# A change to a kernel

A Trainium2 kernel in raw Bass. Each change is traced through the code before it is run; then its result is given, and at the end why.

## The inputs

The reference program's inputs, by name, type and shape:

~~~text
x: float32 [1, 128, 256]
ctx_768: float32 [1, 12544, 192]
L0_xattn_Wq: float32 [256, 256]
L0_xattn_bq: float32 [256]
L0_xattn_Wk: float32 [192, 256]
L0_xattn_bk: float32 [256]
L0_xattn_Wv: float32 [192, 256]
L0_xattn_bv: float32 [256]
L0_xattn_W1: float32 [256, 512]
L0_xattn_b1: float32 [512]
L0_xattn_W2: float32 [512, 256]
L0_xattn_b2: float32 [256]
L0_attn_c_attn_w: float32 [256, 768]
L0_attn_c_attn_b: float32 [768]
L0_attn_c_proj_w: float32 [256, 256]
L0_attn_c_proj_b: float32 [256]
L0_ffn_Wg: float32 [256, 8]
L0_ffn_bg: float32 [8]
L0_ffn_W1: float32 [8, 256, 1024]
L0_ffn_b1: float32 [8, 1024]
L0_ffn_W2: float32 [8, 1024, 256]
L0_ffn_b2: float32 [8, 256]
L1_xattn_Wq: float32 [256, 1024]
L1_xattn_Wk: float32 [192, 1024]
L1_xattn_Wv: float32 [192, 1024]
L1_xattn_Wo: float32 [1024, 256]
L1_xattn_bo: float32 [256]
L1_attn_W: float32 [256, 256]
L1_ffn_router_kernel_DE: float32 [256, 8]
L1_ffn_kernel_gating_EDF: float32 [8, 256, 512]
L1_ffn_kernel_up_EDF: float32 [8, 256, 512]
L1_ffn_kernel_down_EFD: float32 [8, 512, 256]
~~~

## The kernel

This version passes the check below. Parts that the changes do not touch are left out, as marked.

~~~python
from contextlib import ExitStack
import numpy as np
import concourse.bass as bass
from concourse import mybir
F32 = mybir.dt.float32
F16 = mybir.dt.float16
ALU = mybir.AluOpType
ACT = mybir.ActivationFunctionType
AX = mybir.AxisListType
P = 128
EPS = 1e-5
H = 16
VS = 32.0
# ... lines 14 to 17 left out
        self.engine, self.sem, self.n = engine, sem, 0
# ... lines 19 to 22 left out
def bc(ap, axis, shape):
    return ap.unsqueeze(axis).to_broadcast(shape)
def by_rows(region, a, n):
    return region[:, 0:a * n].rearrange("p (a n) -> p a n", a=a)
def perceiver_kernel(nc, d, out):
    _, N_TOK, D = d["x"].shape
    _, M, C = d["ctx_768"].shape
# ... lines 30 to 33 left out
    NT = M // P
# ... lines 35 to 40 left out
    CLEN = CH * P
    assert CLEN == MAXB * MAXC
    CB = C - P
    NF, NF1 = F0 // P, F1 // P
    with ExitStack() as ctx:
        def sb(name, shape, dt):
            return ctx.enter_context(nc.sbuf_tensor(name, shape, dt))
        def sem(name):
            return ctx.enter_context(nc.semaphore(name))
# ... lines 50 to 68 left out
        W = sb("W", [P, 15680], F32)
# ... lines 70 to 73 left out
        att = sb("att", [P, 1024], F32)
        ident = sb("ident", [P, P], F32)
# ... lines 76 to 78 left out
        by16 = sb("by16", [P, H], F32)
# ... lines 80 to 83 left out
        ps = ctx.enter_context(nc.psum_tensor("ps", [P, 8, 512], F32))
# ... lines 85 to 88 left out
        def dram(name, shape, dt=F16):
            return nc.dram_tensor(name, shape, dt, kind="Internal").ap()
# ... lines 91 to 109 left out
        constants, rows_blank, keys_const = sem("constants"), sem("rows_blank"), sem("keys_const")
# ... lines 111 to 119 left out
        max_scored, max_reduced, max_copied, max_merged, maxima_made, shift_made, shift_turned, rows_made = (
            sem(n) for n in ("max_scored", "max_reduced", "max_copied", "max_merged", "maxima_made", "shift_made",
                             "shift_turned", "rows_made"))
        late_scored, late_reduced = sem("late_scored"), sem("late_reduced")
        keys_summed, keys_hi, keys_low = (sem(n) for n in ("keys_summed", "keys_hi", "keys_low"))
# ... lines 125 to 131 stand in the diff
        low_placed = sem("low_placed")
        outT_made, outT_turned = sem("outT_made"), sem("outT_turned")
        tail_blank, cp_blank = sem("tail_blank"), sem("cp_blank")
        sa_centred, sa_exped, sa_turned, sa_copied = (
# ... lines 136 to 153 left out
        def row_select(name):
            return ident[0:8, BR[name]:BR[name] + 1].to_broadcast([8, P])
        class XA:
            pass
        L0, L1 = XA(), XA()
        L0.n, L0.dh, L0.hp, L0.inner = 0, 16, 8, 256
        L0.wq, L0.wk, L0.wv = W[:, 0:512], W[:, 512:1024], W[:, 1024:1536]
        L0.wk16 = wv16[:, :, 256:512]
        L0.wv_low = wv16[:, 3, 0:256], wv16[:, 3, 512:768]
        L0.running = W[:, 5568:7360].bitcast(F16).rearrange("p (h k) -> p h k", h=H // 4)
        L0.k_parts = [W[:, 9152 + 448 * n:9152 + 448 * (n + 1)].bitcast(F16) for n in range(6)]
        L0.copied = [p16_flat[:, n * CLEN:(n + 1) * CLEN] for n in range(3)]
        L0.dram = dram("keys0_hi", (256, M)), dram("keys0_low", (256, M))
        L0.apart, L0.shift_rows = 4, slice(96, 128)
        L1.n, L1.dh, L1.hp, L1.inner = 1, 64, 2, 1024
        L1.wq, L1.wk = stage[:, 0:2048], stage[:, 2048:4096]
        L1.wv, L1.wo = stage[:, 0:2048], stage[:, 2048:4096]
        L1.wv_low = wv16[:, 3, :], q_max[:, 0:1024]
        L1.wk16 = spare.rearrange("p (a n) -> p a n", a=4)
        L1.running = W[:, 8960:14336].bitcast(F16).rearrange("p (h k) -> p h k", h=H // 2)
        L1.k_parts = ([p16_flat[:, n * CLEN:(n + 1) * CLEN] for n in range(4)]
                      + [W[:, 14784 + 448 * n:14784 + 448 * (n + 1)].bitcast(F16) for n in range(2)])
        L1.copied = [r.bitcast(F16) for r in (att[:, 0:672], W[:, 7168:7840], W[:, 7840:8512])]
        L1.dram = dram("keys1_hi", (1024, M)), dram("keys1_low", (1024, M))
        L1.apart, L1.shift_rows = 1, slice(64, 96)
        L0.merge_after, L1.merge_after = 2, 1
        L0.low_after, L1.low_after = 1, 2
        for L in (L0, L1):
            L.nI = L.inner // P
            L.nB = NCH * L.nI
        L0.k0, L1.k0 = 0, L0.nB
        L0.ng, L1.ng = 1, 2
        for L in (L0, L1):
# ... lines 187 to 190 left out
        SECOND_SHIFT = 8
        L0.gw, L1.gw = 256, 512
        L1.vw, L1.per_bank = 2 * L1.dh + 2, 3
# ... lines 194 to 208 left out
        shift_hi, shift_pair = small[:, 176:184].bitcast(F16), small[:, 144:176]
# ... lines 210 to 239 left out
        TURNS = (turns_of0(), turns_of1())
# ... lines 241 to 258 left out
        for L in (L0, L1):
# ... lines 260 to 277 left out
        def part_stores(L, c, g=0):
            last = L.k0 + L.place[c, (g + 1) * (L.nI // L.ng) - 1]
            return [16 * ((last - n) // 3 + 1) for n in range(3)]
        def turn_left(L, i):
# ... lines 282 to 292 left out
            if is_direct(L, h):
                left = [(max_reduced, N_RED[L.n, n, h])]
                return left + [(max_copied, N_COP[L.n, n, h - L.apart])] if L is L1 else left
            return [(max_copied, N_COP[L.n, n, h])]
        KW0_HOMES = stage[:, 0:3584], W[:, 1536:5120]
        KW0 = [r[:, 1792 * k:1792 * (k + 1)].bitcast(F16).rearrange("p (s k) -> p s k", s=4)
               for r in KW0_HOMES for k in range(2)]
        p_whole = [r[:, 1024 * k:1024 * (k + 1)] for r in (p16_flat.bitcast(F32), W[:, 5568:7616]) for k in range(2)]
        VW0, G0 = L0.dh + 1, H // 2
# ... lines 302 to 305 left out
        v_in = [W[:, 11840 + n * VROW:11840 + (n + 1) * VROW] for n in range(3)]
        values_dram = dram("values0", (NCH, P, 2, VROW), F32)
        O0_BANK, T0_BANK = 6, 7
        PAIRS0 = NT // 2
        assert NT % 2 == 0
        late_keys = [W[:, CLEN // 2 * n:CLEN // 2 * (n + 1)].bitcast(F16) for n in range(3)]
        late_parts = W[:, 5120:5120 + G0 * 2 * NCH].rearrange("p (h c) -> p h c", h=G0)
# ... lines 313 to 323 left out
        def bank0(g, t):
            return t % 2 * 2 if g == 0 else t % 3 * 2
        def scored0(n):
            return n // NCH * NT + (n % NCH + 1) * CH
        KW1 = [[W[:, o:o + 3584].bitcast(F16).rearrange("p (h k) -> p h k", h=8) for o in (7168 * n, 7168 * n + 3584)]
               for n in range(2)]
        O1_BANK = 5
        def s_bank(i):
# ... lines 332 to 339 stand in the diff
        def p_split(part, b, j):
            o = (2 * part + b) * 1024 + j * 512
            return p16_flat[:, o:o + 512]
        E0_STAGE = stage[:, 0:2048], stage[:, 2048:4096]
        E0_VALUES = W[:, 11200:13248], W[:, 13248:15296]
        E0_KEYS = W[:, 0:2048], W[:, 2048:4096]
        E0_PROBS = W[:, 4096:6144], p16_flat.bitcast(F32)
        EXPERT0 = 2 * (E0_STAGE, E0_VALUES, E0_KEYS, E0_PROBS)
        F1W = 2 * F1
        def raw1(e, n):
            if e < 6:
                return (ctxT_a_hi, ctxT_a_lo, ctxT_b)[n][:, 2 * F1W * e:2 * F1W * (e + 1)].bitcast(F32)
            return W[:, F1W * (3 * (e - 6) + n):F1W * (3 * (e - 6) + n + 1)]
# ... lines 353 to 365 left out
        wa, wr = by_rows(W[:, 14336:14848], 2, D), by_rows(W[:, 14848:14864], 2, NE)
# ... lines 367 to 372 left out
        v_tok = att[:, 512:512 + D + 16]
# ... lines 374 to 396 left out
        def sync(sp):
            def load_blocks(s, region, src):
                a, n = src.shape[0] // P, src.shape[1]
                sp.dma_start(by_rows(region, a, n), src.rearrange("(a p) n -> p a n", p=P)).then_inc(s, 16)
            def load_split(s, region, src):
                n = src.shape[1]
                sp.dma_start(region[:, 0:n], src[0:P, :]).then_inc(s, 16)
                sp.dma_start(region[0:CB, n:2 * n], src[P:C, :]).then_inc(s, 16)
# ... lines 405 to 410 left out
            def store_keys(L, b):
                c, i = L.blocks[b]
                n = L.k0 + b
                rows, ks = slice(i * P, (i + 1) * P), slice(c * CLEN, (c + 1) * CLEN)
                sp.wait_ge(keys_hi, n + 1)
                sp.dma_start(L.dram[0][rows, ks], k_part(L, b, 0)).then_inc(st_hi[n % 3], 16)
                sp.wait_ge(keys_low, n + 1)
                sp.dma_start(L.dram[1][rows, ks], k_part(L, b, 1)).then_inc(st_low[n % 3], 16)
# ... lines 419 to 439 left out
            def load_values0(n):
# ... lines 441 to 443 left out
                if n >= 3:
                    sp.wait_ge(weighed, weighed0(n - 3))
                sp.dma_start(v_in[n % 3], values_dram[c, :, g, :]).then_inc(ld_val[n % 3], 16)
            def load_keys1(n):
                g, c = n // NCH, n % NCH
                wait_stores(L1, c, g)
                if n >= 2:
                    sp.wait_ge(scored, n_scored1((n - 2) // NCH, ((n - 2) % NCH + 1) * CH - 1, 1))
# ... lines 452 to 454 left out
                ks, rows = slice(c * CLEN, (c + 1) * CLEN), slice(g * 512, (g + 1) * 512)
# ... lines 456 to 521 left out
            sp.wait_ge(scored, 2 * NT)
            load_expert0(0)
            load_expert0(2)
            sp.wait_ge(weighed, NT)
# ... lines 526 to 555 left out
            for n in range(2, 2 * NCH):
                load_keys1(n)
                for e, u in LOADS1.get(n - NCH, ()):
                    sp.wait_ge(values_summed, NT + chunks_used(e) * CH)
                    load_part1(e, u)
            sp.wait_ge(scored, n_scored1(1, (NCH - 1) * CH - 1, 1))
# ... lines 562 to 564 left out
            sp.wait_ge(values_summed, 2 * NT)
# ... lines 566 to 570 left out
        def gpsimd(pool):
# ... lines 572 to 613 left out
            pool.tensor_scalar(bk_scaled, cols[:, bk:bk + 2], VS, None, ALU.mult).then_inc(bk_made, 1)
            pool.wait_ge(bk_made, 1)
            for g in range(2):
                pool.wait_ge(q_hi, g + 1)
                pool.tensor_tensor(q_two[:, g * 1024:(g + 1) * 1024].rearrange("p (h q) -> p h q", h=8),
                                   bc(q_rest[:, g, :], 1, [P, 8, P]), bc(head16[:, :], 2, [P, 8, P]),
                                   ALU.mult).then_inc(q_low, 1)
                pool.wait_ge(q_low, g + 1)
            hi, low, stack = (t.rearrange("p (g s n) -> p g s n", g=2, s=4) for t in (q_max, q_two, q_one))
            for i in range(4):
                rows = slice(32 * i, 32 * (i + 1))
# ... lines 625 to 668 left out
            for j in range(2):
                rows = slice(64 * j, 64 * (j + 1))
# ... lines 671 to 701 left out
        def tensor(pe):
            def mm(out_, lhsT, rhs, start, stop, **kw):
                return pe.matmul(out_, lhsT, rhs, start=start, stop=stop, **kw)
# ... lines 705 to 707 left out
            def turn_xn(k, bank):
                pe.wait_ge(ln_xn, k + 1)
                pe.transpose(ps[:, bank, 0:P], xn[:, 0:P], ident[:, :])
                pe.transpose(ps[:, bank, P:2 * P], xn[:, P:2 * P], ident[:, :]).then_inc(ln_turned, 1)
            def project_q(L):
                wq = by_rows(L.wq, 2, L.inner)
                pe.wait_ge(ld_w, PROJ_IN[L.n])
                pe.wait_ge(ln_made, 1 if L is L0 else 4)
# ... lines 716 to 738 left out
            def project_keys(L, b, slot):
# ... lines 740 to 754 left out
                for n, (k0, k1) in enumerate(banks):
                    rows = slice(n * CB, (n + 1) * CB)
# ... lines 757 to 774 left out
            def score_pair(L, c, h, slots):
                b = L.place[c, h // L.hp]
                pe.wait_ge(keys_hi, L.k0 + b + 1)
                for n in range(MAXB):
                    for j in range(2):
                        rows, hj = slice(64 * j, 64 * (j + 1)), h + j * L.apart
# ... lines 781 to 784 left out
            def first_pass(L):
                for i, (kind, n, h) in enumerate(TURNS[L.n]):
# ... lines 787 to 789 left out
                    if slot == 3 and BEFORE[L.n][i] is None:
                        pe.wait_ge(q_low, 4) if L is L1 else pe.wait_ge(q_hi, 2)
# ... lines 792 to 795 left out
                    elif kind == "keys":
                        if L is L0 and n == 0:
                            pe.wait_ge(ld_bias, COLS_IN)
                            pe.transpose(ps[:, 3, 0:P], col_in, ident[:, :]).then_inc(cols_turned, 1)
# ... lines 800 to 802 left out
                    elif is_direct(L, h):
                        if n == 0:
                            pe.wait_ge(q_hi, h // L.hp + 1 if L is L0 else 4)
                        if L is L1 and i == len(TURNS[1]) - 1:
                            pe.wait_ge(shift_made, 3)
                            pe.wait_ge(keys_low, L.k0 + L.nB - 1)
                            mm(ps[L.shift_rows, 0, 0:P], shift_pair, ident[:, :], True, True).then_inc(shift_turned, 1)
                        score_pair(L, n, h - L.apart, PAIR[L.n][i - 1:i + 1])
                if L is L0:
                    run_on(T0_BANK, 20)
                    pe.wait_ge(shift_made, 1)
                    pe.wait_ge(values0_out, 4 * NCH)
                    mm(ps[L.shift_rows, O0_BANK, 0:P], shift_pair, ident[:, :], True, True).then_inc(shift_turned, 1)
            def score0(g, t):
                i, n = g * NT + t, g * NCH + t // CH
                bank = bank0(g, t)
                if g and t == 2:
                    pe.wait_ge(late_reduced, len(LATE))
                elif i >= 2:
                    pe.wait_ge(exped, i - 1 if g == 0 or t < 2 else i - 2)
# ... lines 823 to 829 left out
            def weigh0(g, t):
                i, n = g * NT + t, g * NCH + t // CH
                pe.wait_ge(exped, i + 1)
# ... lines 833 to 841 left out
                if t % 2:
                    ins.then_inc(weighed, 1)
# ... lines 844 to 851 left out
            def attend0():
# ... lines 853 to 869 left out
                pe.wait_ge(shift_made, 2)
                mm(ps[L0.shift_rows, T0_BANK, 0:P], shift_pair, ident[:, :], True, True).then_inc(shift_turned, 1)
# ... lines 872 to 880 left out
                for k in range(4):
                    ins = pe.transpose(ps[:, T0_BANK, k * P:(k + 1) * P], att[:, 512 + k * P:512 + (k + 1) * P],
                                       ident[:, :])
                ins.then_inc(outT_turned, 1)
            def score1(g, t, j):
                i, n = (g * NT + t) * 2 + j, g * NCH + t // CH
                if i >= 3:
                    pe.wait_ge(low_made, i - 2)
# ... lines 889 to 896 left out
                    qs = slice((8 * g + hh) * P, (8 * g + hh + 1) * P)
                    o = s_bank(i)[:, k * P:(k + 1) * P]
                    mm(o, both[:, hh, own], q_one[:, qs], True, False)
                    ins = mm(o, hi[:, hh, own], q_two[:, qs], False, True)
# ... lines 901 to 917 stand in the diff
                    ins = mm(o[:, 0:L1.dh + 2], p_split(1, b, h // 4)[:, hh], v4[:, h, 0:L1.dh + 2], False,
                             t == NT - 1, **kw)
                ins.then_inc(weighed, 1)
            def attend1():
# ... lines 922 to 925 left out
                for i in range(2 * NT + 1):
                    g, t = i // NT, i % NT
                    if i < 2 * NT:
                        if i == 1:
# ... lines 930 to 947 stand in the diff
                    else:
                        pe.wait_ge(att_made, 2)
# ... lines 950 to 955 stand in the diff
            turn_xn(0, 6)
            project_q(L0)
            pe.wait_ge(ident16_made, 1)
# ... lines 959 to 962 left out
            for i in range(2):
                ins = pe.transpose(ps[:, 0, i * P:(i + 1) * P], att[:, i * P:(i + 1) * P], ident[:, :])
            ins.then_inc(step_pe, 1)
            def add_causal(r):
                mm(ps[:, 4 + r, :], ident[:, :], bc(causal[:, :], 1, [P, 4, P]), True, False, skip_group_check=True)
# ... lines 968 to 986 left out
            for bank, first in ((1, 0), (3, 2)):
# ... lines 988 to 997 left out
            for a in range(2):
                for j in range(2):
                    for r in range(4):
                        rows, n = slice(32 * r, 32 * (r + 1)), 2 * a + j
                        ins = mm(ps[:, 4 + r, n * P:(n + 1) * P], q_half[rows, j, a, :], kT[rows, a, :], False, True,
                                 skip_group_check=True)
# ... lines 1004 to 1065 left out
            for e in range(NE + 1):
                if e < NE:
                    hidden0(e)
                if e == 0:
                    pe.wait_ge(gate_made, 1)
                    pe.transpose(ps[0:8, 0, 0:P], g_w, ident[:, :]).then_inc(step_pe, 1)
# ... lines 1072 to 1086 left out
            for n, parts in enumerate(((4,), (5, 6), (7,))):
                pe.wait_ge(att_parts, n + 1)
# ... lines 1089 to 1111 left out
            pe.transpose(ps[:, 2, 0:P], mask, ident[:, :]).then_inc(step_pe, 1)
            pe.wait_ge(step_dve, D_KEPT)
            pe.transpose(ps[:, 5, 0:P], prob, ident[:, :]).then_inc(step_pe, 1)
# ... lines 1115 to 1169 left out
        def scalar(act):
            def exp(out_, in_, scale=1.0):
                return act.activation(out_, in_, ACT.Exp, scale=scale)
            def copy_xnT(k, bank):
                act.wait_ge(ln_turned, k + 1)
                act.copy(xnT[:, :, :], ps[:, bank, 0:2 * P].rearrange("p (a b) -> p a b", a=2)).then_inc(ln_made, 1)
# ... lines 1176 to 1181 left out
            def keys_out(L, b, slot):
# ... lines 1183 to 1193 left out
                else:
                    ins = act.copy(dst, src)
                ins.then_inc(keys_hi, 1)
            def copy_maxima(L, c, h, slot):
                banks = 2 if L is L0 else 3
                src = ps[:, 2 * slot:2 * slot + banks, 0:MAXC]
                act.wait_ge(max_scored, n_max(L, c, h if L is L0 else h + 1))
# ... lines 1201 to 1206 left out
                act.copy(dst.rearrange("p (n k) -> p n k", n=banks), src).then_inc(max_copied, 1)
            def values0_copy(c, u, slot):
                a, b = VPARTS[u]
                src = ps[:, 2 * slot, :].rearrange("p (g h c) -> p g h c", g=2, c=L0.dh)
# ... lines 1211 to 1214 left out
                act.copy(dst[:, :, :, 0:L0.dh], src[:, :, 0:(b - a) * G0, :]).then_inc(values0_out, 1)
            def first_pass(L):
                for i, (kind, n, h) in enumerate(TURNS[L.n]):
                    if kind == "ab":
# ... lines 1219 to 1221 left out
                        act.copy(ctxT_a_hi[:, n * CLEN:(n + 1) * CLEN],
                                 ps[:, i % 4 * 2, :].bitcast(F16)[:, 0:CLEN]).then_inc(hi_out, 1)
                    elif kind == "keys":
                        if L is L0 and n == 0:
                            act.wait_ge(cols_turned, 1)
                            act.copy(cols[:, :], ps[:, 3, 0:P]).then_inc(cols_made, 1)
                            act.wait_ge(bk_made, 1)
                        keys_out(L, n, PAIR[L.n][i])
# ... lines 1230 to 1235 stand in the diff
            def attend0():
                first_pass(L0)
                load_exp_table()
                for g in range(2):
                    for t in range(NT):
                        i, bank = g * NT + t, bank0(g, t)
                        act.wait_ge(scored, i + 1)
                        if i >= 4:
                            act.wait_ge(weighed, i // 2 - 1)
                        exp(p_whole[i % 4].rearrange("p (b k) -> p b k", b=2), ps[:, bank:bank + 2, :],
# ... lines 1246 to 1259 stand in the diff
                            act.copy(v_tile(i)[:, :, 0:L1.dh],
                                     v_bank(i).rearrange("p (h c) -> p h c", h=8)).then_inc(values_hi_act, 1)
                        for j in range(2):
                            bank = s_bank(2 * i + j)
                            act.wait_ge(scored, n_scored1(g, t, j))
                            if i >= 2:
# ... lines 1266 to 1271 stand in the diff
                if second:
                    act.wait_ge(gate_pr, 3)
                    exp(g_pr, g_pr).then_inc(gate_exped, 1)
            copy_xnT(0, 6)
# ... lines 1276 to 1285 left out
            act.copy(v_tok[:, 0:D], ps[:, 2, 0:D]).then_inc(step_act, 1)
            for r in range(4):
# ... lines 1288 to 1290 left out
                if r:
                    act.wait_ge(sa_turned, r)
                    act.copy(sa_probT[:, 4 * (r - 1):4 * r, :].rearrange("p n q -> p (n q)"), ps[:, r - 1, :]).then_inc(sa_copied, 1)
            act.wait_ge(sa_turned, 4)
            act.copy(sa_probT[:, 12:16, :].rearrange("p n q -> p (n q)"), ps[:, 3, :]).then_inc(sa_copied, 1)
# ... lines 1296 to 1315 left out
            for e in range(NE):
                gelu0(e)
                if e == 0:
                    act.wait_ge(step_pe, PE_WT)
                    act.copy(wT, ps[0:8, 0, 0:P]).then_inc(step_act, 1)
# ... lines 1321 to 1327 left out
            act.activation(L1.wk16[CB:P, 2, :], wk_b, ACT.Copy, scale=VS).then_inc(wk_scaled, 1)
# ... lines 1329 to 1333 left out
            for j in range(2):
                rows = slice(64 * j, 64 * (j + 1))
                act.activation(by_head[rows, :, :, j, :], q4[rows], ACT.Copy, scale=0.125).then_inc(q_hi, 1)
            attend1()
            for n, (a, b, bank) in enumerate(((0, 4, 3), (4, 7, 0), (7, 8, 1))):
                act.wait_ge(wo_turned, n + 1)
                act.copy(attT1[:, a:b, :], ps[:, bank, 0:(b - a) * P].rearrange("p (a q) -> p a q", q=P)).then_inc(wo_in, 1)
            act.wait_ge(step_pe, PE_WROWS)
            act.copy(w_rows, ps[:, 7, 0:D]).then_inc(step_act, 1)
# ... lines 1343 to 1346 left out
            act.copy(kept_maskT[:, P:2 * P], ps[:, 2, 0:P]).then_inc(step_act, 1)
            act.wait_ge(step_pe, PE_KEPT)
            act.copy(kept_maskT[:, 0:P], ps[:, 5, 0:P]).then_inc(step_act, 1)
# ... lines 1350 to 1358 left out
        def vector(dve):
            settle = Settle(dve, dve_own)
            def ts(out_, a, s1, s2, op0, op1=None):
                if op1 is None:
                    return dve.tensor_scalar(out_, a, s1, None, op0)
                return dve.tensor_scalar(out_, a, s1, s2, op0, op1)
            def tt(out_, a, b, op):
                return dve.tensor_tensor(out_, a, b, op)
            def layernorm(k):
# ... lines 1368 to 1370 left out
                ts(rstd, mv[:, 1:2], EPS, None, ALU.add).then_inc(ln_var, 1)
                dve.wait_ge(ln_rstd, k + 1)
                ts(xn[:, :], x[:, :], mv[:, 0:1], rstd, ALU.subtract, ALU.mult).then_inc(ln_xn, 1)
            def residual(bank, value, n):
                dve.wait_ge(step_pe, value)
                tt(x[:, :], ps[:, bank, 0:D], x[:, :], ALU.add).then_inc(x_made, 1)
                dve.wait_ge(x_made, n)
            def split_chunk(c):
# ... lines 1379 to 1381 left out
                tt(ctx16[c % 4][:, :, C:2 * C], whole, ctx16[c % 4][:, :, 0:C], ALU.subtract).then_inc(ctx_split, 1)
            def keys_low_out(L, b, slot):
# ... lines 1384 to 1389 left out
                if L is L0:
                    i = b % L.nI
                    ins = dve.scalar_tensor_tensor(out=low, in0=src, scalar=bk_scaled[:, i:i + 1], in1=hi,
                                                   op0=ALU.add, op1=ALU.subtract)
                else:
                    ins = tt(low, src, hi, ALU.subtract)
                ins.then_inc(keys_low, 1)
            def merge(L, c, h):
# ... lines 1398 to 1402 left out
                tt(own, own, L.copied[m % 3], ALU.max).then_inc(max_merged, 1)
            def first_pass(L):
                turns, first_maxima = TURNS[L.n], maxima1(0)
                for i in range(len(turns) + 2):
# ... lines 1407 to 1413 left out
                    elif kind == "lo":
                        dve.wait_ge(lo_turned, n + 1)
                        dve.tensor_copy(ctxT_a_lo[:, n * CLEN:(n + 1) * CLEN],
                                        ps[:, i % 4 * 2, :].bitcast(F16)[:, 0:CLEN]).then_inc(lo_out, 1)
                        if n == 0:
                            place_q0()
                    elif kind == "max" and is_direct(L, h):
                        if L is L1 and i == len(turns) - 1:
                            add_shifts(0, 0)
                        dve.wait_ge(max_scored, n_max(L, n, h))
                        pair = PAIR[L.n][i]
                        if L is L0:
                            ins = dve.tensor_reduce(mpart[:, among(L, h), n:n + 1], ps[:, 2 * pair:2 * pair + 2, 0:MAXC],
                                                    AX.XY, ALU.max)
                        else:
                            ins = dve.tensor_reduce(mpart[:, h // 2, n:n + 1], ps[:, 2 * pair + 1, 0:MAXC], AX.X, ALU.max)
# ... lines 1430 to 1432 left out
                    if 0 <= i - L.merge_after < len(turns):
# ... lines 1434 to 1436 left out
                        if L is L1 and kind == "max" and is_direct(L, h) and L.place[n, h // L.hp] > GB1 + 2:
                            next(first_maxima, None)
                if L is L0:
# ... lines 1440 to 1442 left out
                    for _ in range(4):
                        w //= 2
                        settle(tt(L.running[:, :, 0:w], L.running[:, :, 0:w], L.running[:, :, w:2 * w], ALU.max))
# ... lines 1446 to 1450 left out
            def shift0(g):
                own = slice(G0 * g, G0 * (g + 1))
                mx, hi16 = mx_all[:, own], shift_hi[:, own]
                settle(ts(mx, mx, -1.0 / VS, EXP_SHIFT, ALU.mult, ALU.add))
                settle(dve.tensor_copy(hi16, mx))
                dve.tensor_copy(shift_pair[:, own], hi16)
                tt(shift_pair[:, H + G0 * g:H + G0 * (g + 1)], mx, hi16, ALU.subtract).then_inc(shift_made, 1)
            def place_shift0(g, bank):
                rows, heads = L0.shift_rows, slice(G0 * g, G0 * (g + 1))
                dve.wait_ge(shift_turned, g + 1)
                dve.wait_ge(rows_blank, 1)
                tt(q_one[rows, g * 1024:(g + 1) * 1024].rearrange("p (h q) -> p h q", h=8),
                   bc(ps[rows, bank, 0:P], 1, [32, 8, P]), bc(by16[rows, heads], 2, [32, 8, P]),
                   ALU.mult).then_inc(rows_made, 1)
# ... lines 1465 to 1475 left out
            def maxima1(g):
                pairs, own = slice(4 * g, 4 * (g + 1)), slice(8 * g, 8 * (g + 1))
                last, mx, hi16 = small[:, 376 + 4 * g:380 + 4 * g], mx_all[:, own], shift_hi[:, own]
                running = L1.running[:, pairs, :]
                of_group = [key for key in N_COP if key[0] == 1 and key[2] // 8 == g]
                dve.wait_ge(max_merged, max(N_MRG[key] for key in of_group if key in N_MRG))
                dve.wait_ge(max_reduced, max(N_RED[1, c, h + 1] for _, c, h in of_group))
                settle(tt(running[:, :, 0:MAXC], running[:, :, 0:MAXC], running[:, :, MAXC:2 * MAXC], ALU.max))
                yield
                heads = running.rearrange("p u (n k) -> p u n k", n=3)[:, :, 0:3:2, :]
                w = MAXC
                for _ in range(3):
                    w //= 2
                    settle(tt(heads[:, :, :, 0:w], heads[:, :, :, 0:w], heads[:, :, :, w:2 * w], ALU.max))
                    yield
                dve.tensor_reduce(last, mpart[:, pairs, :], AX.X, ALU.max)
                dve.tensor_reduce(mx.rearrange("p (u j) -> p u j", j=2), heads[:, :, :, 0:w], AX.X,
                                  ALU.max).then_inc(maxima_made, 1)
                dve.wait_ge(maxima_made, 3 + g)
                yield
                reduced = mx.rearrange("p (u j) -> p u j", j=2)[:, :, 1]
                settle(tt(reduced, reduced, last, ALU.max))
                settle(ts(mx, mx, -1.0 / VS, EXP_SHIFT, ALU.mult, ALU.add))
                yield
                settle(dve.tensor_copy(hi16, mx))
                dve.tensor_copy(shift_pair[:, own], hi16)
                tt(shift_pair[:, H + 8 * g:H + 8 * (g + 1)], mx, hi16, ALU.subtract).then_inc(shift_made, 1)
            def add_shifts(g, bank):
                rows, heads = L1.shift_rows, slice(8 * g, 8 * (g + 1))
                dve.wait_ge(shift_turned, 3 + g)
                dve.wait_ge(rows_blank, 3)
                tt(q_two[rows, g * 1024:(g + 1) * 1024].rearrange("p (h q) -> p h q", h=8),
                   bc(ps[rows, bank, 0:P], 1, [32, 8, P]), bc(by16[rows, heads], 2, [32, 8, P]),
                   ALU.mult).then_inc(rows_made, 1)
            def place_q0():
                dve.wait_ge(q_projected, 2)
                dve.wait_ge(cols_made, 1)
                for g in range(2):
                    settle(ts(qT[:, g, :], ps[:, 7, g * P:(g + 1) * P], col("L0_xattn_bq", g), 0.25, ALU.add, ALU.mult))
                    settle(dve.tensor_copy(q_part[:, g, :], qT[:, g, :]))
                    tt(q_rest[:, g, :], qT[:, g, :], q_part[:, g, :], ALU.subtract)
                    tt(q_max[:, g * 1024:(g + 1) * 1024].rearrange("p (h q) -> p h q", h=8),
                       bc(q_part[:, g, :], 1, [P, 8, P]), bc(head16[:, :], 2, [P, 8, P]), ALU.mult).then_inc(q_hi, 1)
# ... lines 1519 to 1532 stand in the diff
                dve.tensor_copy(att[:, 512:1024], ps[:, O0_BANK, :]).then_inc(outT_made, 1)
                dve.wait_ge(outT_turned, 1)
                o = ps[:, T0_BANK, :].rearrange("p (h c) -> p h c", h=H)
                inv = small[:, 16:32]
                settle(ts(inv, o[:, :, L0.dh], VS, None, ALU.mult))
# ... lines 1538 to 1563 stand in the diff
                dve.wait_ge(att_made, 2)
            def attend0():
                first_pass(L0)
                dve.wait_ge(values0_out, 4 * NCH)
                dve.memset(cp, 0.0).then_inc(cp_blank, 1)
                late_maxima()
                settle(dve.tensor_reduce(quarter, head16[:, :].rearrange("p (a j) -> p j a", j=2), AX.X, ALU.add))
                ts(quarter, quarter, 0.25, None, ALU.mult)
                dve.memset(ones32, 1.0)
# ... lines 1573 to 1593 stand in the diff
                g3, q3 = (t.rearrange("p (e j) -> p e j", e=NE) for t in (grid, eq))
                logits = ps[:, bank, 0:NE]
                dve.wait_ge(gate_in, k + 1)
                settle(dve.tensor_reduce(mxe, logits, AX.X, ALU.max))
                ts(g_pr, logits, mxe, None, ALU.subtract).then_inc(gate_pr, 1)
                dve.wait_ge(gate_exped, k + 1)
                settle(dve.tensor_reduce(tot, g_pr, AX.X, ALU.add))
                settle(dve.reciprocal(tot, tot))
                settle(ts(g_pr, g_pr, tot, None, ALU.mult))
                pj, pe_ = bc(g_pr, 1, [P, NE, NE]), bc(g_pr, 2, [P, NE, NE])
                tt(g3, pj, pe_, ALU.is_gt)
                settle(tt(q3, pj, pe_, ALU.is_equal))
                settle(tt(q3, q3, lower[:, :, :], ALU.mult))
                settle(tt(g3, g3, q3, ALU.add))
                settle(dve.tensor_reduce(rank, g3, AX.X, ALU.add))
                last = ts(rank, rank, 1.5, None, ALU.is_lt)
                if second:
                    settle(dve.tensor_reduce(mxe, g_pr, AX.X, ALU.max))
                    ts(g_pr, g_pr, mxe, None, ALU.subtract).then_inc(gate_pr, 1)
# ... lines 1613 to 1615 left out
                settle(tt(g_w, g_pr, rank, ALU.mult))
                settle(dve.tensor_reduce(tot, g_w, AX.X, ALU.add))
                if not second:
                    settle(ts(tot, tot, 1e-6, None, ALU.add))
                settle(dve.reciprocal(tot, tot))
                ts(g_w, g_w, tot, None, ALU.mult).then_inc(gate_made, 1)
                dve.wait_ge(gate_made, k + 1)
            def add_expert(p, first):
# ... lines 1624 to 1626 left out
                dve.scalar_tensor_tensor(out=x[:, :], in0=ps[:, 6 + b, 0:D], scalar=g[:, e:e + 1], in1=x[:, :],
                                         op0=ALU.mult, op1=ALU.add).then_inc(exp_added, 1)
# ... lines 1629 to 1632 left out
            dve.tensor_copy(ident16[:, :], ident[:, :]).then_inc(ident16_made, 1)
# ... lines 1634 to 1641 left out
            ts(sa_attT[:, 1, :], ps[:, 0, P:2 * P], col("L0_xattn_bv", 1), None, ALU.add).then_inc(step_dve, 1)
# ... lines 1643 to 1657 left out
            for r in range(4):
# ... lines 1659 to 1661 left out
                tt(sa_prob[:, 4 * r:4 * (r + 1), :], scores, bc(own, 2, [P, 4, P]), ALU.subtract).then_inc(sa_centred, 1)
            for r in range(4):
# ... lines 1664 to 1667 left out
                tt(sa_out[:, own], ps[:, r, 0:P], per_sum[:, own], ALU.mult).then_inc(sa_scaled, 1)
# ... lines 1669 to 1673 left out
            def split_hidden(e, k):
# ... lines 1675 to 1680 left out
                tt(low, hT2[e % 2][:, own, :], hi, ALU.subtract).then_inc(h_split, 1)
# ... lines 1682 to 1709 left out
            for j in range(2):
                rows = slice(64 * j, 64 * (j + 1))
                dve.scalar_tensor_tensor(out=low[0:CB, :, :, j, :], in0=q4[rows], scalar=0.125, in1=hi[rows, :, :, j, :],
                                         op0=ALU.mult, op1=ALU.subtract).then_inc(q_low, 1)
# ... lines 1714 to 1717 left out
            ts(wsum, wsum, 0.01, None, ALU.mult).then_inc(step_dve, 1)
# ... lines 1719 to 1723 left out
            ts(tmx, tmx, -1.0 / 16, None, ALU.mult).then_inc(step_dve, 1)
# ... lines 1725 to 1728 left out
            dve.scalar_tensor_tensor(out=mask, in0=prob, scalar=0.01, in1=prob, op0=ALU.is_lt,
                                     op1=ALU.mult).then_inc(step_dve, 1)
            dve.wait_ge(step_dve, D_MASK)
            tt(prob, prob, mask, ALU.subtract).then_inc(step_dve, 1)
# ... lines 1733 to 1738 left out
            dve.scalar_tensor_tensor(out=x[:, :], in0=ps[:, 3, 0:D], scalar=spr, in1=x[:, :], op0=ALU.mult,
                                     op1=ALU.add).then_inc(x_made, 1)
# ... lines 1741 to 1745 left out
            tt(xT_parts[1], xnT[:, :, :], xT_parts[0], ALU.subtract).then_inc(x_split, 1)
            for p in range(NE):
# ... lines 1748 to 1753 left out
                if e < SPLIT:
# ... lines 1755 to 1757 left out
                    tt(low, fuse[b], hi, ALU.subtract).then_inc(hid_made, 1)
                else:
                    tt(flat, up, sg, ALU.mult).then_inc(hid_made, 1)
# ... lines 1761 to 1769 left out
_OUTS = [((1, 128, 256), "float32")]
def kernel(**inputs):
# ... lines 1772 to 1781 left out
    shape, dtype = _OUTS[0]
# ... lines 1783 to 1786 left out
~~~

## The check

Each version is built for the chip and then run in the instruction-level simulator with its race detector on. The run must end, and the outputs must be finite and agree with the reference within bounds. A version can fail by a data race, a semaphore race, a deadlock, NaN or inf, wrong values, a read of memory that it has not written, or a refusal by the build. The simulator fills memory that was never written with NaN and refuses most reads of bytes that still belong to an earlier tile. The race detector takes semaphore waits and drains, with what follows from them, as order. Queue order serves between TensorE's matmuls and transposes, except in the row-tile case below; on another engine it does not order a compute instruction's write after an earlier compute instruction's read, whatever the distance. It also counts as data races, when nothing orders them, two engines on one PSUM bank and 32-partition quadrant, reads included; two matmuls from different row tiles of one tiling mode into one bank and quadrant; and two Pool instructions in which different Q7 cores both read or both write the same 16 partitions, the cores being counted from each operand's start partition. A wait on an engine's compute instruction covers its earlier compute instructions. Most reads of SBUF or PSUM bytes last written under another tensor's name are refused, padding included.

## Change 1, to the kernel above

~~~diff
--- before.py
+++ after.py
@@ -125,7 +125,7 @@
         values_summed, values_hi, values_hi_act, values_made = (
             sem(n) for n in ("values_summed", "values_hi", "values_hi_act", "values_made"))
         values0_summed, values0_out = sem("values0_summed"), sem("values0_out")
-        sums_read = sem("sums_read")
+        sums_read, sums_copied, sums_added = sem("sums_read"), sem("sums_copied"), sem("sums_added")
         scored, exped, low_made, weighed, att_made = (
             sem(n) for n in ("scored", "exped", "low_made", "weighed", "att_made"))
         wo_turned, wo_in, att_parts = sem("wo_turned"), sem("wo_in"), sem("att_parts")
@@ -332,8 +332,17 @@
             return ps[:, i % 3, :]
         def v_bank(i):
             return ps[:, 3 + i % 2, 0:L1.gw]
+        def act_copies(i):
+            return i % 2 == 1 or i < SECOND_SHIFT or i == NT
+        def n_copies(i):
+            by_act = sum(act_copies(k) for k in range(i + 1))
+            return by_act if act_copies(i) else i + 1 - by_act
         def n_scored1(g, t, j):
             return 2 * NT + (g * NT + t) * 2 + j + 1
+        RAW1 = W[:, 14864:15254], W[:, 15254:15644], att[:, 512:772]
+        def sums_of(b, region):
+            nh = min(L1.per_bank, 8 - b * L1.per_bank)
+            return region[:, 0:nh * L1.vw].rearrange("p (h c) -> p h c", h=nh)
         def out_cols(h):
             o = (h % L1.per_bank) * L1.vw
             return ps[:, O1_BANK + h // L1.per_bank, o:o + L1.vw]
@@ -901,17 +910,17 @@
                 ins.then_inc(scored, 1)
             def weigh1(g, t):
                 i, b = g * NT + t, t % 2
-                pe.wait_ge(exped, n_scored1(g, t, 1))
                 pe.wait_ge(values_made, i + 1)
-                pe.wait_ge(low_made, 2 * i + 2)
                 if t == 0 and g == 0:
                     pe.wait_ge(max_copied, len(N_COP))
                     pe.wait_ge(max_reduced, len(N_RED))
                 v4 = v_tile(i)
                 kw = dict(skip_group_check=True)
                 for h in range(8):
+                    if h % 4 == 0:
+                        pe.wait_ge(low_made, 2 * i + h // 4 + 1)
                     if t == 0 and g and h % L1.per_bank == 0:
-                        pe.wait_ge(sums_read, h // L1.per_bank + 1)
+                        pe.wait_ge(*((sums_read, 1), (sums_copied, 1), (sums_read, 2))[h // L1.per_bank])
                     o = out_cols(h)
                     hh = slice(h % 4 * P, (h % 4 + 1) * P)
                     mm(o, p_split(0, b, h // 4)[:, hh], v4[:, h, :], t == 0 and h % L1.per_bank == 0, False, **kw)
@@ -930,18 +939,13 @@
                             pe.wait_ge(max_copied, len(N_COP))
                         if i >= 2:
                             pe.wait_ge(values_made, i - 1)
-                        if i == SECOND_SHIFT:
-                            pe.wait_ge(shift_made, 4)
-                            pe.wait_ge(low_made, 2 * i - 2)
-                            mm(ps[L1.shift_rows, 2 * i % 3, 0:P], shift_pair, ident[:, :], True,
-                               True).then_inc(shift_turned, 1)
                         if i == FIRST:
                             pe.wait_ge(low_placed, 1)
                         value_products(v_bank(i), t, L1.wv_low, slice(g * L1.gw, (g + 1) * L1.gw)).then_inc(values_summed, 1)
                         if i == 0:
                             pe.wait_ge(q_placed, 2)
                             pe.wait_ge(rows_made, 3)
-                        if i == SECOND_SHIFT:
+                        if i == SECOND_SHIFT + 1:
                             pe.wait_ge(rows_made, 4)
                         for j in range(2):
                             score1(g, t, j)
@@ -950,6 +954,11 @@
                         for k in range(4):
                             ins = pe.transpose(ps[:, 3, k * P:(k + 1) * P], att[:, k * P:(k + 1) * P], ident[:, :])
                         ins.then_inc(wo_turned, 1)
+                    if i == SECOND_SHIFT:
+                        pe.wait_ge(shift_made, 4)
+                        pe.wait_ge(low_made, 2 * i)
+                        mm(ps[L1.shift_rows, (2 * i - 1) % 3, 0:P], shift_pair, ident[:, :], True,
+                           True).then_inc(shift_turned, 1)
                     if i:
                         weigh1((i - 1) // NT, (i - 1) % NT)
             pe.wait_ge(constants, 1)
@@ -1230,6 +1239,8 @@
                     elif kind == "values":
                         values0_copy(n, h, PAIR[L.n][i])
                     elif kind == "max" and not is_direct(L, h):
+                        if L is L1 and i == len(TURNS[1]) - 2:
+                            load_exp_table()
                         copy_maxima(L, n, h, PAIR[L.n][i])
             def load_exp_table():
                 exp(small[:, 10:11], minus_half[:, :])
@@ -1246,14 +1257,13 @@
                             1.0 / VS).then_inc(exped, 1)
             def attend1():
                 first_pass(L1)
-                load_exp_table()
                 for n, value in enumerate(part_stores(L1, NCH - 1, 1)):
                     act.wait_ge(st_hi[n], value)
                     act.wait_ge(st_low[n], value)
                 for g in range(2):
                     for t in range(NT):
                         i = g * NT + t
-                        if i % 2:
+                        if act_copies(i):
                             act.wait_ge(values_summed, i + 1)
                             if i >= 2:
                                 act.wait_ge(weighed, NT + i - 1)
@@ -1266,6 +1276,9 @@
                                 act.wait_ge(weighed, NT + i - 1)
                             exp(p_split(0, t % 2, j), bank, 1.0 / VS)
                             exp(bank, bank, 1.0 / VS).then_inc(exped, 1)
+                        if i == NT:
+                            act.wait_ge(weighed, 2 * NT)
+                            act.copy(sums_of(1, RAW1[1]), sums_of(1, ps[:, O1_BANK + 1, :])).then_inc(sums_copied, 1)
             def gate(k, second):
                 act.wait_ge(gate_pr, 1 if k == 0 else 2)
                 exp(g_pr, g_pr).then_inc(gate_exped, 1)
@@ -1519,14 +1532,13 @@
             def split_values1(i):
                 v4 = v_tile(i)
                 vp = v_bank(i).rearrange("p (h c) -> p h c", h=8)
-                if i % 2 == 0:
+                if act_copies(i):
+                    dve.wait_ge(values_hi_act, n_copies(i))
+                else:
                     dve.wait_ge(values_summed, i + 1)
-                    if i >= 2:
-                        dve.wait_ge(weighed, NT + i - 1)
+                    dve.wait_ge(weighed, NT + i - 1)
                     dve.tensor_copy(v4[:, :, 0:L1.dh], vp).then_inc(values_hi, 1)
-                    dve.wait_ge(values_hi, i // 2 + 1)
-                else:
-                    dve.wait_ge(values_hi_act, i // 2 + 1)
+                    dve.wait_ge(values_hi, n_copies(i))
                 tt(v4[:, :, L1.dh + 2:L1.vw], vp, v4[:, :, 0:L1.dh], ALU.subtract).then_inc(values_made, 1)
             def normalise0():
                 dve.wait_ge(weighed, NT)
@@ -1538,26 +1550,37 @@
                 settle(dve.reciprocal(inv, inv))
                 tt(att[:, 0:D].rearrange("p (h c) -> p h c", h=H), o[:, :, 0:L0.dh], bc(inv, 2, [P, H, L0.dh]),
                    ALU.mult).then_inc(att_made, 1)
-            def normalise1(g):
+            def normalise1():
                 dh, vw, gw, per = L1.dh, L1.vw, L1.gw, L1.per_bank
                 inv = small[:, 224:232]
-                dve.wait_ge(weighed, NT + (g + 1) * NT)
-                for h0 in range(0, 8, per):
-                    nh = min(per, 8 - h0)
-                    o = ps[:, O1_BANK + h0 // per, 0:nh * vw].rearrange("p (h c) -> p h c", h=nh)
-                    a = att[:, g * gw + h0 * dh:g * gw + (h0 + nh) * dh].rearrange("p (h c) -> p h c", h=nh)
+                dve.wait_ge(weighed, 3 * NT)
+                for b in range(3):
+                    h0 = b * per
+                    o = sums_of(b, ps[:, O1_BANK + b, :])
+                    nh = o.shape[1]
+                    a = att[:, gw + h0 * dh:gw + (h0 + nh) * dh].rearrange("p (h c) -> p h c", h=nh)
                     i = inv[:, h0:h0 + nh]
                     ts(i, o[:, :, dh], VS, None, ALU.mult)
                     settle(dve.tensor_copy(a, o[:, :, 0:dh]))
-                    if g:
-                        dve.reciprocal(i, i)
-                        settle(tt(a, o[:, :, dh + 2:vw], a, ALU.add))
-                        tt(a, a, bc(i, 2, [P, nh, dh]), ALU.mult).then_inc(att_parts, 1)
-                    else:
-                        tt(a, o[:, :, dh + 2:vw], a, ALU.add).then_inc(sums_read, 1)
+                    dve.reciprocal(i, i)
+                    settle(tt(a, o[:, :, dh + 2:vw], a, ALU.add))
+                    tt(a, a, bc(i, 2, [P, nh, dh]), ALU.mult).then_inc(att_parts, 1)
+            def read_sums1(b):
+                dve.wait_ge(weighed, 2 * NT)
+                dve.tensor_copy(sums_of(b, RAW1[b]), sums_of(b, ps[:, O1_BANK + b, :])).then_inc(sums_read, 1)
             def divide1():
+                dh, vw, per = L1.dh, L1.vw, L1.per_bank
                 inv = small[:, 224:232]
-                dve.wait_ge(sums_read, 3)
+                dve.wait_ge(sums_read, 2)
+                dve.wait_ge(sums_copied, 1)
+                for b in range(3):
+                    h0, o = b * per, sums_of(b, RAW1[b])
+                    nh = o.shape[1]
+                    ts(inv[:, h0:h0 + nh], o[:, :, dh], VS, None, ALU.mult)
+                    tt(att[:, h0 * dh:(h0 + nh) * dh].rearrange("p (h c) -> p h c", h=nh), o[:, :, dh + 2:vw],
+                       o[:, :, 0:dh], ALU.add).then_inc(sums_added, 1)
+                    yield
+                dve.wait_ge(sums_added, 3)
                 settle(dve.reciprocal(inv, inv))
                 a = att[:, 0:L1.gw].rearrange("p (h c) -> p h c", h=8)
                 tt(a, a, bc(inv, 2, [P, 8, L1.dh]), ALU.mult).then_inc(att_made, 1)
@@ -1573,21 +1596,23 @@
                 normalise0()
             def attend1():
                 first_pass(L1)
-                second_maxima = maxima1(1)
+                second_maxima, first_sums = maxima1(1), divide1()
                 for g in range(2):
                     for t in range(NT):
                         i = g * NT + t
                         if i == SECOND_SHIFT:
-                            add_shifts(1, 2 * i % 3)
+                            add_shifts(1, (2 * i - 1) % 3)
                         split_values1(i)
                         for j in range(2):
                             dve.wait_ge(exped, n_scored1(g, t, j))
                             tt(p_split(1, t % 2, j), s_bank(2 * i + j), p_split(0, t % 2, j),
                                ALU.subtract).then_inc(low_made, 1)
                             next(second_maxima, None)
-                        if i == NT + 3:
-                            divide1()
-                    normalise1(g)
+                            if i == NT:
+                                read_sums1(2 * j)
+                        if i > NT:
+                            next(first_sums, None)
+                normalise1()
             def gate(k, bank, second):
                 mxe, tot, rank = small[:, 256:257], small[:, 257:258], small[:, 264:272]
                 grid, eq = small[:, 272:336], small[:, 336:400]
~~~

### Trace

1. Hunks in order.
- Semaphores `sums_copied` and `sums_added` are new.
- Helpers are new: `act_copies`, `n_copies`, `RAW1` (W[14864:15254], W[15254:15644], att[512:772]) and `sums_of`.
- `weigh1` drops its `exped` wait, splits `low_made` per four heads, and takes per-bank waits on `sums_read`/`sums_copied`.
- The second shift matmul moves behind the scores of i = 8, into bank `(2 * i - 1) % 3`. The `rows_made` 4 wait moves to i = 9.
- `load_exp_table` moves into the first pass.
- ScalarE copies v for i < 8, for odd i and for i = NT. At i = NT it also copies bank 6 to RAW1[1].
- `split_values1`, `normalise1`, `divide1` and VectorE's `attend1` are rewritten, and `read_sums1` is new.

2. Copy counts. ScalarE copies 0..7, then odd i, then NT, so `n_copies(7)` = 8 and `n_copies(9)` = 9. On VectorE i = 8 gives 9 - 8 = 1 and i = 10 gives 11 - 9 = 2. At NT (even, from `assert NT % 2 == 0`) ScalarE's count rises by one and VectorE's does not. At NT + 2 VectorE's count is one above that of NT - 2. Each semaphore has one incrementing engine, and the counts match its order.

3. Reuse of v tiles. Layer 0 leaves `weighed` at NT, and `weigh1` number k leaves it at NT + k + 1. A copy for i waits NT + i - 1, which is `weigh1(i-2)` finished. VectorE's copy keeps that wait without `if i >= 2`, and its smallest i is 8. The bank v_bank(i) is rewritten only behind `values_made >= i - 1`, the split of i - 2, which itself follows the ScalarE copy. ScalarE and VectorE read one v bank in turn, joined by `values_hi_act`.

4. Does ScalarE's new write of v_tile(0) collide with an older user? It waits `values_summed` 1 and has passed the `st_hi`/`st_low` waits. The home of `v_tile` is in a left-out line. v_tile(1) was already written by ScalarE behind waits of the same kind. Nothing printed shows a clash, but this stays a residual risk.

5. Removal of the `exped` wait in `weigh1`. VectorE increments `low_made` after waiting `exped` for the same (t, j). `low_made >= 2*i+1` therefore covers both parts of half 0, and 2*i+2 at h = 4 covers half 1. Heads 0..3 read `p_split(·, b, 0)` only, so the split is exact.

6. Second shift, i = 8. Scores 16 and 17 go to banks 1 and 2, with waits `low_made` 14 and 15. VectorE reached 16 at the end of i = 7, so neither blocks. Next come `shift_made` 4 and `low_made` 16, and the matmul goes to bank 15 % 3 = 0. Score 15 was the last user of bank 0, and `low_made` 16 says VectorE's read is done, with ScalarE's exp before it. `second_maxima` needs seven `next` calls, finished at i = 3, so `shift_made` 4 is reached.

7. VectorE at i = 8 calls `add_shifts(1, 0)` first and waits `shift_turned` 4. TensorE needs nothing of VectorE's i = 8 before that, so no cycle forms. Bank 0 is next written by score 18 at i = 9, behind `rows_made` 4. `add_shifts` writes q_two columns 1024:2048, which scores use only for g = 1. ScalarE works on banks 1 and 2 meanwhile. Bank order is closed.

8. Handover at i = NT. TensorE issues scores 2NT and 2NT + 1, then `weigh1(NT-1)`, giving `weighed` 2NT. VectorE: low_made 2NT+1, read bank 5 after `weighed` 2NT, low_made 2NT+2, read bank 7. ScalarE: both exps, then `weighed` 2NT, then the bank 6 copy.
TensorE at NT + 1: score 2NT+2 waits 2NT and score 2NT+3 waits 2NT+1. `weigh1(NT)` then waits low_made 2NT+1 and `sums_read` 1 at h = 0, `sums_copied` 1 at h = 3, low_made 2NT+2 at h = 4 and `sums_read` 2 at h = 6. VectorE and ScalarE need nothing of NT + 1 for these, so there is no deadlock.
Banks 5, 6 and 7 are each restarted only after their own reader. `start` is set at h = 0, 3 and 6, in step with those waits.

9. RAW1 sizes. `vw` = 130, so three heads take 390 and 14864 + 390 = 15254, + 390 = 15644 ≤ 15680. Two heads take 260, which fits 512:772. `wr` ends at 14864. The first matmul writes all 130 columns of each head, so nothing unwritten is copied. Operands are fp32 PSUM reads to SBUF on ScalarE and VectorE, which is legal.

10. Older bytes under RAW1. L1.k_parts 4 and 5 hold W[14784:15680]. ScalarE waited `st_hi` and `st_low` for the last stores before any exp of the second pass, and VectorE follows through `exped`. L1.copied[0] holds att[0:672] and overlaps RAW1[2]. Its merge reads on VectorE are covered by `dve.wait_ge(max_merged, ...)` in `maxima1(0)` and `maxima1(1)`, both before i = NT. Loads in left-out lines into this strip cannot be judged.

11. `divide1` steps: NT+1, NT+2 and NT+3 treat b = 0, 1, 2, and the fourth `next` at NT+4 runs the tail. `sums_read` 2 and `sums_copied` 1 stand before the first read, and `sums_added` 3 before the reciprocal. That wait covers the earlier `ts` writes to `inv` too. The outputs att[0:192], [192:384] and [384:512] do not touch RAW1[2].

12. Does `normalise1` write att[512:] or `inv` while older reads are open? Reads of RAW1[2] are closed by `sums_added` 3, and reads of `inv` by `dve.wait_ge(att_made, 2)` ending `divide1`. Within its loop, `settle` stands between `ts` and `reciprocal`, and between the add and the multiply.

13. The final transposes write bank 3 after `att_made` 2, which no longer says anything about late splits. The last reader is the split of 2NT - 2, and `weigh1(2NT-2)` already waited `values_made` 2NT - 1 on TensorE. Closed.

14. `load_exp_table` one turn before the end affects only the scratch column small[10:11]. It is called there in place of right after the pass, and the copies that follow are plain. A table left unloaded would not alter values: a load is placed before each activation that needs one.

15. Weighing: no printed line shows a fault. The riskiest new access is RAW1[2] over att[512:772], closed by the `max_merged` waits before it and `sums_added` 3 after it. Next comes the bank 0 shift, closed by `low_made` 16 and `rows_made` 4. The unseen home of `v_tile(0)` leaves some doubt. The forecast is a pass.

Verdict before the run: it passes the check (chance of passing: 82 in 100).

### Result

The version passed the check. It also gave the right result on a Trainium2 chip.

## Why change 1 passed

A near version failed with a data race:

~~~text
PsumBankConflict: PSUM bank conflict (core 0): PE WRITE(ps) and the earlier DVE READ(ps) both use PSUM bank 7, partitions 64-95, and nothing orders them: the earlier instruction is DVE instruction #921 and engine PE is only synchronized with DVE instructions through #920.
Prior Instruction I-24825 : DVE TensorTensor wait:S[rows_blank]>=3 out=[dt.float16@q_all_set+660480:[[10240, 32], [1, 1024]]] in=[dt.float32@ps_set+265988:[[4096, 32], [0, 8], [1, 128]], dt.float32@by16_set+1032:[[16, 32], [1, 8], [0, 128]]] op=AluOpType.mult  update:S[rows_made]++1
[cut]
~~~

From that version to this one (the hunks that bear on the fault; one other is left out):

~~~diff
--- before.py
+++ after.py
@@ -329,5 +329,4 @@
                for n in range(2)]
         O1_BANK = 5
-        SHIFT1_HOME = ps[L1.shift_rows, 7, 2 * L1.vw:2 * L1.vw + P]
         def s_bank(i):
             return ps[:, i % 3, :]
@@ -941,8 +940,4 @@
                         if i >= 2:
                             pe.wait_ge(values_made, i - 1)
-                        if i == SECOND_SHIFT:
-                            pe.wait_ge(shift_made, 4)
-                            mm(SHIFT1_HOME, shift_pair, ident[:, :], False, True,
-                               skip_group_check=True).then_inc(shift_turned, 1)
                         if i == FIRST:
                             pe.wait_ge(low_placed, 1)
@@ -951,5 +946,5 @@
                             pe.wait_ge(q_placed, 2)
                             pe.wait_ge(rows_made, 3)
-                        if i == NT:
+                        if i == SECOND_SHIFT + 1:
                             pe.wait_ge(rows_made, 4)
                         for j in range(2):
@@ -960,4 +955,9 @@
                             ins = pe.transpose(ps[:, 3, k * P:(k + 1) * P], att[:, k * P:(k + 1) * P], ident[:, :])
                         ins.then_inc(wo_turned, 1)
+                    if i == SECOND_SHIFT:
+                        pe.wait_ge(shift_made, 4)
+                        pe.wait_ge(low_made, 2 * i)
+                        mm(ps[L1.shift_rows, (2 * i - 1) % 3, 0:P], shift_pair, ident[:, :], True,
+                           True).then_inc(shift_turned, 1)
                     if i:
                         weigh1((i - 1) // NT, (i - 1) % NT)
@@ -1514,10 +1514,10 @@
                 dve.tensor_copy(shift_pair[:, own], hi16)
                 tt(shift_pair[:, H + 8 * g:H + 8 * (g + 1)], mx, hi16, ALU.subtract).then_inc(shift_made, 1)
-            def add_shifts(g, turned):
+            def add_shifts(g, bank):
                 rows, heads = L1.shift_rows, slice(8 * g, 8 * (g + 1))
                 dve.wait_ge(shift_turned, 3 + g)
                 dve.wait_ge(rows_blank, 3)
                 tt(q_two[rows, g * 1024:(g + 1) * 1024].rearrange("p (h q) -> p h q", h=8),
-                   bc(turned, 1, [32, 8, P]), bc(by16[rows, heads], 2, [32, 8, P]),
+                   bc(ps[rows, bank, 0:P], 1, [32, 8, P]), bc(by16[rows, heads], 2, [32, 8, P]),
                    ALU.mult).then_inc(rows_made, 1)
             def place_q0():
@@ -1602,5 +1602,5 @@
                         i = g * NT + t
                         if i == SECOND_SHIFT:
-                            add_shifts(1, SHIFT1_HOME)
+                            add_shifts(1, (2 * i - 1) % 3)
                         split_values1(i)
                         for j in range(2):
~~~

The tightest place is the second shift. At i = 8 TensorE writes it into bank `(2 * i - 1) % 3`, which is 0, on partitions 64-95, and VectorE's `add_shifts` reads it there. `weigh1(7)` follows at once but writes only banks 5 to 7. Bank 0 is next written by score 18 at i = 9, behind `pe.wait_ge(rows_made, 4)`, which the `add_shifts` multiply increments. The `low_made` 16 that score 18 also waits for would not do, because VectorE makes it before that read. Before the shift is written, `pe.wait_ge(low_made, 2 * i)` closes VectorE's read of score 15 in bank 0.

The near version kept the shift in bank 7 (`SHIFT1_HOME`) and waited for `rows_made` 4 only at `i == NT`. Its message names DVE instruction #921, a TensorTensor updating `rows_made`, against a PE write to bank 7. The PE instruction is not printed; likely it is head 6 or 7 of `weigh1(7)`. Its latest VectorE wait is `low_made` 16, which fits "only synchronized with DVE instructions through #920".

The message supplies the rule, and the Trainium skill's PSUM page agrees: two engines on one bank and 32-partition quadrant must be ordered, even at disjoint columns. That page gives `PSUM_COLLISION` for an overlap on a chip; the near version there is not run.

The trace in hindsight. The forecast was right. Step 7 decided it: bank 0 is next written by score 18, behind `rows_made` 4; step 6 closed the earlier use of the bank. No step's conclusion is found false. Only the "no longer" in step 13 is wrong: the old code made `att_made` 2 at i = NT + 3, so it said nothing about late splits there either. Recounted and holding: `n_copies` 8, 9, 1 and 2; seven `next` calls, the last at i = 3; score 18 at i = 9 in bank 0; 390 and 260 columns, ending at 15644 and 772. Steps 4 and 10 rested on left-out lines: the home of `v_tile` and possible loads into the W strip. The passing run shows no conflict at either place in the simulator, and the chip run gave right results. Step 15 ranked `RAW1[2]` above the shift, while the near version broke at the shift.

To carry over. When a small result is parked in a PSUM bank for another engine to read, find the next TensorE write to that bank and quadrant, at any column, and check that a wait issued before it covers that read rather than an earlier instruction of the reader.
